# Causal multi-head attention beside a top-2 mixture-of-experts layer, with residual

A Trainium2 kernel in raw Bass, and a series of changes to it. Each change is traced through the code, then its result is given.

The kernel normalizes four batches of 512 tokens, then runs 16-head causal attention and a two-of-eight expert feed-forward on the result and adds both to the input. All engines walk one Python list, `order`, and each issues its own share of every entry in that sequence. Attention takes 16 steps of four heads: q and k are split into bfloat16 parts through DRAM, a first score pass finds row maxima, and a second pass feeds `exp1` and the product with v. Routing sorts tokens by expert into 39 blocks of 128 rows, which the `ffn` units pipeline through `xs`, `FM`, `fx`, `FH` and `hid` before `gather` and `combine` bring the rows back. Counting semaphores order everything across engines, and `link` waits order dependent instructions on the vector and Pool engines.

## The inputs

The reference program's inputs, by name, type and shape:

~~~text
L0_attn_x: float32 [4, 512, 128]
L0_attn_W_qkv: float32 [128, 384]
L0_attn_b_qkv: float32 [384]
L0_attn_W_o: float32 [128, 128]
L0_attn_b_o: float32 [128]
L0_ffn_Wg: float32 [8, 128]
L0_ffn_W1: float32 [8, 256, 128]
L0_ffn_W2: float32 [8, 256, 128]
L0_ffn_W3: float32 [8, 128, 256]
~~~

## The kernel

This version passes the check below.

~~~python
from contextlib import ExitStack
import concourse.bass as bass
from concourse import mybir
ALU = mybir.AluOpType
ACT = mybir.ActivationFunctionType
AX = mybir.AxisListType
F32 = mybir.dt.float32
BF16 = mybir.dt.bfloat16
I32 = mybir.dt.int32
U32 = mybir.dt.uint32
P = 128
HEADS = 16
DK = 8
QUAD = 4
EXPERTS = 8
TOP = 2
EPS = 1e-5
MASKED = -3.0e38
Q_PART = (0, 0, 0, 1, 1, 2)
K_PART = (0, 1, 2, 0, 1, 0)
TERM_ROWS = len(Q_PART) * DK
SHIFT_ROW = 64
SHIFT_PARTS = 3
VW = 16
ROWS = 96
CHUNKS = (((0, 0, 0),), ((1, 0, 0),), ((0, 1, 0), (0, 3, 384)), ((1, 1, 0), (1, 3, 384)), ((0, 2, 0), (1, 2, 256)))
DIAGONALS = ((0, 512, 5), (1408, 512, 2), (2304, 512, 1))
MAX_GROUPS = tuple((3, c, 1) for c in range(4)) + tuple((2, c, 1) for c in range(4)) + ((1, 0, 2), (1, 2, 2), (0, 0, 4))
NMAX = len(MAX_GROUPS)
NEXP = 2 * len(CHUNKS)
def chunk_of(c, j):
    for n, parts in enumerate(CHUNKS):
        for head, tile, col in parts:
            if (head, tile) == (c % 2, j):
                return 5 * (c // 2) + n, col
def attention_and_experts(nc, x, w_qkv, b_qkv, bqk_t, w_o, b_o, wg_t, w12_t, w3_t, out):
    B, T, D = x.shape
    F = w12_t.shape[2] // 2
    TILES = T // P
    NT = B * TILES
    QUADS = HEADS // QUAD
    STEPS = B * QUADS
    FC = F // P
    SLOTS = NT * P * TOP
    NBLK = SLOTS // P + EXPERTS - 1
    SCALE = float(DK) ** -0.5
    FIRST_FFN = 4
    assert D == P and T == 512 and HEADS * DK == D and FC == 2
    with ExitStack() as ctx:
        def sb(name, shape, dt=F32):
            return ctx.enter_context(nc.sbuf_tensor(name, shape, dt))
        def bank(name):
            return ctx.enter_context(nc.psum_tensor(name, [P, 512], F32))
        def sem(name):
            return ctx.enter_context(nc.semaphore(name))
        qk_dram = nc.dram_tensor("qk_parts_dram", [B, P, 2, 3, T], BF16).ap()
        xs_dram = nc.dram_tensor("sorted_x_dram", [NBLK * P, D], F32).ap()
        ys_dram = nc.dram_tensor("sorted_y_dram", [NBLK * P, D], F32).ap()
        OTS = QUADS + 1
        wqkv = sb("wqkv", [P, 3 * D])
        wvg = sb("wvg", [P, D + EXPERTS])
        wo = sb("wo", [P, D])
        w12 = sb("w12", [P, EXPERTS, 2 * F])
        w3 = sb("w3", [P, EXPERTS, FC, D])
        bq = sb("bq", [P, 2])
        bv_row = sb("bv_row", [P, D])
        bo_row = sb("bo_row", [P, D])
        ident = sb("ident", [P, P])
        ident_bf = sb("ident_bf", [P, P], BF16)
        ones_bf = sb("ones_bf", [P, P], BF16)
        before = sb("before", [P, P], BF16)
        future = sb("future", [P, P], BF16)
        iota_e = sb("iota_e", [P, EXPERTS])
        iota_128 = sb("iota_128", [P, NT])
        iota_blk = sb("iota_blk", [P, NBLK])
        tri_e = sb("tri_e", [P, EXPERTS, EXPERTS])
        zeros = sb("zeros", [P, 1024])
        ones_rows = sb("ones_rows", [SHIFT_PARTS, QUAD * T], BF16)
        xt = sb("xt", [P, NT, D])
        xn = sb("xn", [P, NT, D])
        xa = sb("xa", [P, NT, D])
        xnT = sb("xnT", [P, B, T])
        stats = sb("stats", [P, NT, 6])
        mv = sb("mv", [P, NT, 2])
        ve = sb("ve", [P, NT])
        sd = sb("sd", [P, NT])
        rstd = sb("rstd", [P, NT])
        nmr = sb("nmr", [P, NT])
        early = sb("early", [P, 6 * T])
        qkf = early[:, 0:4 * T].rearrange("p (n w t) -> p n w t", n=2, w=2)
        rest = early[:, 4 * T:6 * T].rearrange("p (w t) -> p w t", w=2)
        parts = sb("parts", [P, 2, 2, 3, T], BF16)
        qx = sb("qx", [P, QUADS, QUAD, T], BF16)
        kx = sb("kx", [P, QUADS, QUAD, T], BF16)
        v = sb("v", [P, B, TILES, HEADS, VW])
        nmax = sb("nmax", [P, 2, QUAD, TILES])
        nmr_rows = sb("nmr_rows", [TILES * QUAD, 2, P])
        nm_rest = sb("nm_rest", [TILES * QUAD, 2, P])
        nm_parts = sb("nm_parts", [TILES * QUAD, 2, 3, P], BF16)
        probs = sb("probs", [P, 2, NEXP * 512])
        ot = sb("ot", [P, OTS, T])
        rden = sb("rden", [P, HEADS])
        on = xnT[:, 0, :].rearrange("p (i d) -> p i d", i=TILES)
        onT = xnT[:, 1, :]
        sc = sb("sc", [P, NT, EXPERTS])
        mx = sb("mx", [P, NT, 8])
        ix = sb("ix", [P, NT, 8], U32)
        ixf = sb("ixf", [P, NT, TOP])
        onehot = sb("onehot", [P, NT * TOP, EXPERTS], BF16)
        dsc = sb("dsc", [P, NT])
        esc = sb("esc", [P, NT])
        prob = sb("prob", [P, TOP, NT])
        cnt = sb("cnt", [P, EXPERTS], BF16)
        total = sb("total", [P, EXPERTS])
        over = sb("over", [P, EXPERTS, NT])
        nblk = sb("nblk", [P, EXPERTS])
        first = sb("first", [P, EXPERTS])
        last = sb("last", [P, EXPERTS])
        first128 = sb("first128", [P, EXPERTS])
        tri_t = sb("tri_t", [P, EXPERTS, EXPERTS])
        rank = sb("rank", [P, NT * TOP, EXPERTS])
        posf = sb("posf", [P, NT * TOP])
        pos = sb("pos", [P, NT * TOP], U32)
        past = sb("past", [P, NBLK, EXPERTS])
        ebf = sb("ebf", [P, NBLK])
        eb = sb("eb", [P, NBLK], I32)
        NXS = 4
        xs = sb("xs", [P, NXS, D])
        fx = early[:, 0:3 * 512].rearrange("p (n f) -> p n f", n=3)
        th = sb("th", [P, F])
        hid = sb("hid", [P, 2, F])
        yg = w12[:, :, :].rearrange("p e (n d) -> p (e n) d", d=D)
        acc = early[:, 5 * 512:6 * 512].rearrange("p (n d) -> p n d", n=4)
        SM = [bank(f"SM{i}") for i in range(2)]
        ST = [bank(f"ST{i}") for i in range(2)]
        PO = bank("PO")
        M = bank("M")
        FH = bank("FH")
        FM = bank("FM")
        s_x = [sem(f"x_in{b}") for b in range(B)]
        s_w = sem("w_in")
        s_wf = sem("ffn_w_in")
        s_const = sem("const_done")
        s_pc = sem("pool_chain")
        s_zero = sem("zeros_done")
        s_wvg = sem("wvg_done")
        s_dc = sem("dve_chain")
        s_ve = sem("var_done")
        s_sd = sem("sd_done")
        s_rstd = sem("rstd_done")
        s_xn = sem("xn_done")
        s_acc = sem("last_batch_experts_added")
        s_m = sem("misc_written")
        s_mf = sem("misc_read")
        s_part = sem("parts_done")
        s_rest = sem("rest_done")
        s_bounce = [sem(f"parts_in_dram{b}") for b in range(B)]
        s_slot = [sem(f"qkx_in{g}") for g in range(QUADS)]
        s_shift = [sem(f"shift_in{g}") for g in range(QUADS)]
        s_fill = [sem(f"qkx_filled{g}") for g in range(QUADS)]
        s_v = sem("v_done")
        s_v1 = sem("v_ones_done")
        s_sm = sem("scores_written")
        s_max = sem("max_done")
        s_nm = sem("negmax_parts")
        s_st = sem("scoresT_written")
        s_exp = sem("exp_done")
        s_sel = sem("causal_done")
        s_po = sem("pv_written")
        s_poz = sem("pv_cleared")
        s_ot = sem("pv_read")
        s_oh = sem("onehot_done")
        s_ds = sem("score_gap_done")
        s_es = sem("score_gap_exp")
        s_rank = sem("rank_written")
        s_pos = sem("pos_done")
        s_eb = sem("block_expert_done")
        s_xz = sem("sorted_x_cleared")
        s_xs_out = sem("sorted_x_out")
        s_xs = [sem(f"block_in{i}") for i in range(NXS)]
        s_f1 = sem("ffn_mid_written")
        s_fx = sem("ffn_mid_read")
        s_fh = sem("h_written")
        s_th = sem("tanh_done")
        s_hid = sem("hidden_done")
        s_ys = [sem(f"y_out{i}") for i in range(3)]
        s_yg = [sem(f"y_in{t}") for t in range(NT)]
        s_res = sem("result_done")
        s_out = sem("out_written")
        UNITS = NBLK + 3
        AHEAD = 2
        beside = {(s, k): [] for s in range(STEPS + 3) for k in range(NMAX)}
        def put(at, *work):
            beside[at // NMAX, at % NMAX].append(work)
        for s in range(STEPS):
            if s + AHEAD < STEPS:
                put(NMAX * s + 10, "shift", s + AHEAD)
            put(NMAX * (s + 1) + 4, "pv", s)
        for b in range(B - 1):
            at = NMAX * (QUADS * (b + 1) + 1)
            for i in range(TILES):
                put(at + 1 + 2 * i, "otT", b, i)
            put(at + 9, "onT", b)
            put(at + 10, "wo", b)
        for n in range(NT * TOP):
            put(1 + n, "scatter", n)
        for u in range(UNITS):
            put(NMAX * (FIRST_FFN + u // 5) + (0, 2, 4, 6, 8)[u % 5], "ffn", u)
        done = NMAX * (FIRST_FFN + UNITS // 5 + 1)
        for t in range(NT):
            put(done + 2 * t, "gather", t)
            put(done + 2 * t + 5, "combine", t)
        order = []
        for b in range(B):
            order += [("ln", b), ("xnT", b), ("q", b), ("k", b), ("v", b, 0), ("v", b, 1)]
        order.append(("route",))
        for s in range(AHEAD):
            order += [("max1", s, k) for k in range(NMAX)] + [("shift", s)]
        for s in range(STEPS + 3):
            for k in range(NMAX):
                if s + AHEAD < STEPS:
                    order.append(("max1", s + AHEAD, k))
                if s < STEPS and k < NEXP:
                    order.append(("exp1", s, k))
                order += beside[s, k]
        order += [("otT", B - 1, i) for i in range(TILES)] + [("onT", B - 1), ("wo", B - 1)]
        MISC = ("xnT", "q", "k", "v", "shift", "otT", "onT", "wo")
        turn = {w: n for n, w in enumerate([w for w in order if w[0] in MISC])}
        def in_order(table):
            for w in order:
                if w[0] in table:
                    table[w[0]](*w[1:])
        x_v = x.rearrange("b (t p) d -> p b t d", p=P)
        out_v = out.rearrange("b (t p) d -> p (b t) d", p=P)
        block = ctx.enter_context(nc.Block())
        @block.sync
        def _(sp):
            for b in range(B):
                sp.dma_start(xt[:, TILES * b:TILES * (b + 1), :], x_v[:, b]).then_inc(s_x[b], 16)
            sp.dma_start(w12[:, :, :], w12_t).then_inc(s_wf, 16)
            sp.dma_start(w3[:, :, :, :], w3_t).then_inc(s_wf, 16)
            sp.wait_ge(s_zero, 1)
            for n in range(0, NBLK, 8):
                m = min(8, NBLK - n)
                sp.dma_start(xs_dram[n * P:(n + m) * P, :].rearrange("(p r) d -> p (r d)", p=P),
                             zeros[:, 0:m * D]).then_inc(s_xz, 16)
            def bounce(b):
                sp.wait_ge(s_rest, 2 * b + 2)
                sp.dma_start(qk_dram[b], parts[:, b % 2]).then_inc(s_bounce[b], 16)
            def quad_in(s):
                b, g = s // QUADS, s % QUADS
                if s >= QUADS:
                    sp.wait_ge(s_st, NEXP * (s - QUADS + 1))
                if g == 0:
                    sp.wait_ge(s_bounce[b], 16)
                if s >= QUADS:
                    sp.dma_start(qx[SHIFT_ROW:SHIFT_ROW + SHIFT_PARTS, g].rearrange("p c t -> p (c t)"),
                                 zeros[0:SHIFT_PARTS, :].bitcast(BF16)).then_inc(s_slot[g], 16)
                src = qk_dram[b].rearrange("(h d) w a t -> w a d h t", d=DK)
                hs = slice(QUAD * g, QUAD * (g + 1))
                for n in range(len(Q_PART)):
                    rows = slice(DK * n, DK * (n + 1))
                    sp.dma_start(qx[rows, g], src[0, Q_PART[n], :, hs]).then_inc(s_slot[g], 16)
                    sp.dma_start(kx[rows, g], src[1, K_PART[n], :, hs]).then_inc(s_slot[g], 16)
            def shift(s):
                g = s % QUADS
                sp.wait_ge(s_nm, s + 1)
                for a in range(SHIFT_PARTS):
                    sp.dma_start(qx[SHIFT_ROW + a:SHIFT_ROW + a + 1, g].rearrange("p c (i j) -> p (c i) j", j=P),
                                 nm_parts[:, s % 2, a, :]).then_inc(s_shift[g], 16)
            def block_in(n):
                if n == 0:
                    sp.wait_ge(s_xs_out, 16 * NT * TOP)
                if n >= NXS:
                    sp.wait_ge(s_f1, n - NXS + 1)
                sp.dma_start(xs[:, n % NXS, :], xs_dram[n * P:(n + 1) * P, :]).then_inc(s_xs[n % NXS], 16)
            def ffn(u):
                if u == 0:
                    for n in range(NXS - 1):
                        block_in(n)
                if u + NXS - 1 < NBLK:
                    block_in(u + NXS - 1)
                if u >= 3:
                    sp.wait_ge(s_fx, u + 1)
                    sp.dma_start(ys_dram[(u - 3) * P:(u - 2) * P, :], fx[:, u % 3, 384:512]).then_inc(s_ys[u % 3], 16)
            def parts_out(b):
                bounce(b)
                if b == 0:
                    for s in range(QUADS):
                        quad_in(s)
            def exp1(s, k):
                if k == 2 and s >= 1 and s + QUADS - 1 < STEPS:
                    quad_in(s + QUADS - 1)
            def rows_out(b):
                sp.wait_ge(s_res, TILES * (b + 1) if b < B - 1 else TILES * (B - 1) + 1)
                ts = slice(TILES * b, TILES * (b + 1))
                sp.dma_start(out_v[:, ts, :], xt[:, ts, :]).then_inc(s_out, 16)
            def combine(t):
                if t % TILES == TILES - 1 and t < NT - TILES:
                    rows_out(t // TILES)
            in_order({"k": parts_out, "shift": shift, "exp1": exp1, "ffn": ffn, "combine": combine})
            rows_out(B - 1)
            sp.wait_ge(s_out, 16 * B)
        @block.gpsimd
        def _(pool):
            n_chain = [0]
            def link(ins):
                n_chain[0] += 1
                ins.then_inc(s_pc, 1)
                pool.wait_ge(s_pc, n_chain[0])
            g = nc.gpsimd
            link(g.memset(ident[:], 0.0))
            g.affine_select(out=ident[:], in_=ident[:], compare_op=ALU.not_equal, fill=1.0, base=0,
                            pattern=[[-1, P]], channel_multiplier=1).then_inc(s_const, 1)
            def normalize(b):
                pool.wait_ge(s_x[b], 16)
                pool.wait_ge(s_rstd, b + 1)
                for t in range(TILES * b, TILES * (b + 1)):
                    ins = g.tensor_scalar(xn[:, t, :], xt[:, t, :], rstd[:, t:t + 1], nmr[:, t:t + 1], ALU.mult, ALU.add)
                ins.then_inc(s_xn, 1)
            pool.wait_ge(s_const, 1)
            g.tensor_copy(ident_bf[:], ident[:]).then_inc(s_const, 1)
            link(g.memset(future[:], 0.0))
            g.affine_select(out=future[:], in_=future[:], compare_op=ALU.is_ge, fill=MASKED, base=0,
                            pattern=[[-1, P]], channel_multiplier=1).then_inc(s_const, 1)
            def rest_of(b):
                pool.wait_ge(s_part, 2 * b + 1)
                if b:
                    pool.wait_ge(s_rest, 2 * b)
                g.tensor_tensor(rest[:, :, :], qkf[:, b % 2], parts[:, b % 2, :, 0, :], ALU.subtract).then_inc(s_rest, 1)
                pool.wait_ge(s_part, 2 * b + 2)
                g.tensor_tensor(parts[:, b % 2, :, 2, :], rest[:, :, :], parts[:, b % 2, :, 1, :],
                                ALU.subtract).then_inc(s_rest, 1)
            g.memset(v[:].rearrange("p a b c d -> p (a b c) d")[:, :, DK + 1:VW], 0.0)
            g.memset(v[:].rearrange("p a b c d -> p (a b c) d")[:, :, DK:DK + 1], 1.0).then_inc(s_v1, 1)
            link(g.memset(before[:], 1.0))
            g.affine_select(out=before[:], in_=before[:], compare_op=ALU.is_gt, fill=0.0, base=0,
                            pattern=[[1, P]], channel_multiplier=-1).then_inc(s_const, 1)
            g.iota(iota_e[:], [[1, EXPERTS]], base=0, channel_multiplier=0, allow_small_or_imprecise_dtypes=True)
            g.iota(iota_128[:], [[P, NT]], base=0, channel_multiplier=0, allow_small_or_imprecise_dtypes=True)
            g.iota(iota_blk[:], [[1, NBLK]], base=0, channel_multiplier=0, allow_small_or_imprecise_dtypes=True)
            link(g.memset(tri_e[:], 1.0))
            g.affine_select(out=tri_e[:], in_=tri_e[:], compare_op=ALU.is_gt, fill=0.0, base=0,
                            pattern=[[1, EXPERTS], [-1, EXPERTS]], channel_multiplier=0).then_inc(s_const, 1)
            def causal(s, pair):
                pool.wait_ge(s_exp, NEXP * s + 5 * (pair + 1))
                for at, _, n in DIAGONALS:
                    base = 2560 * pair + at - at % 512
                    view = probs[:, s % 2, base:base + 512 * n].rearrange("p (a b) -> p a b", b=512)[:, :, at % 512:at % 512 + P]
                    ins = g.affine_select(out=view, in_=view, compare_op=ALU.is_ge, fill=0.0, base=0,
                                          pattern=[[0, n], [1, P]], channel_multiplier=-1)
                ins.then_inc(s_sel, 1)
            def shift(s):
                r, q = nmr_rows[:, s % 2, :], nm_parts[:, s % 2]
                e = nm_rest[:, s % 2, :]
                pool.wait_ge(s_mf, turn["shift", s] + 1)
                if s >= 2:
                    pool.wait_ge(s_shift[s % QUADS - 2 if s % QUADS >= 2 else s % QUADS + 2], 48 * ((s - 2) // QUADS + 1))
                link(g.tensor_scalar(q[:, 0, :], r, 1.0, 0.0, ALU.mult, ALU.add))
                link(g.tensor_tensor(e, r, q[:, 0, :], ALU.subtract))
                link(g.tensor_scalar(q[:, 1, :], e, 1.0, 0.0, ALU.mult, ALU.add))
                g.tensor_tensor(q[:, 2, :], e, q[:, 1, :], ALU.subtract).then_inc(s_nm, 1)
            def scatter(n):
                if n == 0:
                    pool.wait_ge(s_pos, 1)
                    pool.wait_ge(s_xz, 16 * ((NBLK + 7) // 8))
                    pool.wait_ge(s_xn, B)
                g.indirect_dma_start(out=xs_dram[:, :], out_offset=bass.IndirectOffsetOnAxis(ap=pos[:, n:n + 1], axis=0),
                                     in_=xn[:, n // TOP, :], in_offset=None).then_inc(s_xs_out, 16)
            def exp1(s, k):
                if k % 5 == 4:
                    causal(s, k // 5)
            def gather(t):
                if t == 0:
                    for i in range(3):
                        pool.wait_ge(s_ys[i], 16 * len([u for u in range(3, UNITS) if u % 3 == i]))
                for c in range(TOP):
                    n = TOP * t + c
                    g.indirect_dma_start(out=yg[:, n, :], out_offset=None, in_=ys_dram[:, :],
                                         in_offset=bass.IndirectOffsetOnAxis(ap=pos[:, n:n + 1], axis=0)
                                         ).then_inc(s_yg[t], 16)
            in_order({"ln": normalize, "exp1": exp1, "shift": shift, "k": rest_of, "scatter": scatter, "gather": gather})
        @block.scalar
        def _(act):
            a = nc.scalar
            act.dma_start(wqkv[:, :], w_qkv).then_inc(s_w, 16)
            act.dma_start(bq[:, :], bqk_t).then_inc(s_w, 16)
            act.dma_start(wvg[:, D:D + EXPERTS], wg_t).then_inc(s_w, 16)
            act.dma_start(bv_row[:, :], b_qkv[2 * D:3 * D].rearrange("(a d) -> a d", a=1).to_broadcast([P, D])).then_inc(s_w, 16)
            act.dma_start(bo_row[:, :], b_o.rearrange("(a d) -> a d", a=1).to_broadcast([P, D])).then_inc(s_w, 16)
            act.dma_start(wo[:, :], w_o).then_inc(s_w, 16)
            act.wait_ge(s_zero, 2)
            zero_bf = zeros[:, :].bitcast(BF16)
            for g in range(QUADS):
                act.dma_start(qx[TERM_ROWS:ROWS, g], zero_bf[TERM_ROWS:ROWS, :]).then_inc(s_fill[g], 16)
                act.dma_start(kx[TERM_ROWS:SHIFT_ROW, g], zero_bf[TERM_ROWS:SHIFT_ROW, :]).then_inc(s_fill[g], 16)
                act.dma_start(kx[SHIFT_ROW + SHIFT_PARTS:ROWS, g], zero_bf[SHIFT_ROW + SHIFT_PARTS:ROWS, :]).then_inc(s_fill[g], 16)
                act.dma_start(kx[SHIFT_ROW:SHIFT_ROW + SHIFT_PARTS, g], ones_rows[:, :]).then_inc(s_fill[g], 16)
            def root(b):
                act.wait_ge(s_ve, b + 1)
                a.activation(sd[:, TILES * b:TILES * (b + 1)], ve[:, TILES * b:TILES * (b + 1)], ACT.Sqrt).then_inc(s_sd, 1)
            def xnT_read(b):
                act.wait_ge(s_m, turn["xnT", b] + 1)
                a.copy(xnT[:, b, :], M[:, :]).then_inc(s_mf, 1)
            def k_parts(b):
                act.wait_ge(s_mf, turn["k", b] + 1)
                if b >= 2:
                    act.wait_ge(s_bounce[b - 2], 16)
                a.copy(parts[:, b % 2, :, 0, :], qkf[:, b % 2]).then_inc(s_part, 1)
                act.wait_ge(s_rest, 2 * b + 1)
                a.copy(parts[:, b % 2, :, 1, :], rest[:, :, :]).then_inc(s_part, 1)
            def exp1(s, k):
                n = NEXP * s + k
                act.wait_ge(s_st, n + 1)
                if s >= 2 and k == 0:
                    act.wait_ge(s_po, s - 1)
                a.activation(probs[:, s % 2, 512 * k:512 * (k + 1)], ST[n % 2][:, :], ACT.Exp).then_inc(s_exp, 1)
            def pv(s):
                act.wait_ge(s_po, s + 1)
                if s >= OTS:
                    act.wait_ge(s_m, turn["otT", (s - OTS) // QUADS, TILES - 1] + 1)
                a.copy(ot[:, s % OTS, :], PO[:, :]).then_inc(s_ot, 1)
            def ffn(u):
                if u == 0:
                    act.wait_ge(s_rest, 2 * B)
                act.wait_ge(s_f1, u + 1)
                if u >= 6:
                    act.wait_ge(s_ys[u % 3], 16 * (u // 3 - 1))
                a.copy(fx[:, u % 3, :], FM[:, :]).then_inc(s_fx, 1)
                if 1 <= u <= NBLK:
                    act.wait_ge(s_fh, u)
                    if u >= 2:
                        act.wait_ge(s_hid, u - 1)
                    a.activation(th[:, :], FH[:, 0:F], ACT.Tanh, scale=0.5).then_inc(s_th, 1)
            def route():
                act.wait_ge(s_ds, 1)
                a.activation(esc[:, :], dsc[:, :], ACT.Exp).then_inc(s_es, 1)
            def onT_read(b):
                act.wait_ge(s_m, turn["onT", b] + 1)
                a.copy(onT[:, :], M[:, :]).then_inc(s_mf, 1)
            in_order({"ln": root, "xnT": xnT_read, "k": k_parts, "exp1": exp1, "pv": pv, "ffn": ffn, "route": route, "onT": onT_read})
        @block.vector
        def _(dve):
            e = nc.vector
            n_chain = [0]
            def link(ins):
                n_chain[0] += 1
                ins.then_inc(s_dc, 1)
                dve.wait_ge(s_dc, n_chain[0])
            e.memset(zeros[:], 0.0).then_inc(s_zero, 1)
            e.memset(ones_rows[:], 1.0).then_inc(s_zero, 1)
            def layer_norm(b):
                ts = slice(TILES * b, TILES * (b + 1))
                dve.wait_ge(s_x[b], 16)
                for t in range(TILES * b, TILES * (b + 1)):
                    ins = e.bn_stats(stats[:, t, :], xt[:, t, :])
                link(ins)
                for t in range(TILES * b, TILES * (b + 1)):
                    ins = e.bn_aggr(mv[:, t, :], stats[:, t, :])
                link(ins)
                e.tensor_scalar(ve[:, ts], mv[:, ts, 1], EPS, None, ALU.add).then_inc(s_ve, 1)
                dve.wait_ge(s_sd, b + 1)
                link(e.reciprocal(rstd[:, ts], sd[:, ts]))
                e.scalar_tensor_tensor(out=nmr[:, ts], in0=mv[:, ts, 0], scalar=-1.0, in1=rstd[:, ts],
                                       op0=ALU.mult, op1=ALU.mult).then_inc(s_rstd, 1)
                if b == 0:
                    dve.wait_ge(s_w, 16 * 6)
                    e.tensor_copy(wvg[:, 0:D], wqkv[:, 2 * D:3 * D]).then_inc(s_wvg, 1)
                    e.memset(ones_bf[:], 1.0)
                    e.memset(PO[:, :], 0.0).then_inc(s_poz, 1)
            def q_read(b):
                dve.wait_ge(s_m, turn["q", b] + 1)
                if b >= 2:
                    dve.wait_ge(s_rest, 2 * b - 3)
                e.tensor_scalar(qkf[:, b % 2, 0, :], M[:, :], bq[:, 0:1], SCALE, ALU.add, ALU.mult).then_inc(s_mf, 1)
            def k_read(b):
                dve.wait_ge(s_m, turn["k", b] + 1)
                e.tensor_scalar(qkf[:, b % 2, 1, :], M[:, :], bq[:, 1:2], None, ALU.add).then_inc(s_mf, 1)
            def v_read(b, half):
                dve.wait_ge(s_m, turn["v", b, half] + 1)
                m = M[:, :].rearrange("p (t c) -> p t c", t=2)
                for i in range(2):
                    t = 2 * half + i
                    e.tensor_tensor(v[:, b, t, :, 0:DK], m[:, i, 0:D].rearrange("p (h d) -> p h d", d=DK),
                                    bv_row[:, :].rearrange("p (h d) -> p h d", d=DK), ALU.add).then_inc(s_v, 1)
                t = TILES * b + 2 * half
                e.tensor_copy(sc[:, t:t + 2, :], m[:, :, D:D + EXPERTS]).then_inc(s_mf, 1)
            def max1(s, k):
                n = NMAX * s + k
                i, c, heads = MAX_GROUPS[k]
                dve.wait_ge(s_sm, n + 1)
                if k == 0 and s >= 2:
                    dve.wait_ge(s_m, turn["shift", s - 2] + 1)
                w = P * (i + 1)
                e.tensor_reduce(nmax[:, s % 2, c:c + heads, i], SM[n % 2][:, 0:heads * w].rearrange("p (c w) -> p c w", w=w),
                                AX.X, ALU.max, negate=True).then_inc(s_max, 1)
            def shift(s):
                dve.wait_ge(s_m, turn["shift", s] + 1)
                if s >= 2:
                    dve.wait_ge(s_nm, s - 1)
                e.tensor_copy(nmr_rows[:, s % 2, :], M[0:TILES * QUAD, 0:P]).then_inc(s_mf, 1)
            def otT(b, i):
                dve.wait_ge(s_m, turn["otT", b, i] + 1)
                m = M[:, :].rearrange("p (h r) -> p h r", r=32)
                link(e.reciprocal(rden[:, :], m[:, :, DK]))
                if b:
                    dve.wait_ge(s_m, turn["onT", b - 1] + 1)
                e.tensor_tensor(on[:, i, :].rearrange("p (h d) -> p h d", d=DK), m[:, :, 0:DK],
                                rden[:, :, None].to_broadcast([P, HEADS, DK]), ALU.mult).then_inc(s_mf, 1)
            def wo_read(b):
                dve.wait_ge(s_m, turn["wo", b] + 1)
                ts = slice(TILES * b, TILES * (b + 1))
                m = M[:, :].rearrange("p (t d) -> p t d", d=D)
                if b == B - 1:
                    dve.wait_ge(s_res, NT - TILES)
                    dve.wait_ge(s_acc, TILES)
                    e.tensor_tensor(xt[:, ts, :], m, xa[:, ts, :], ALU.add).then_inc(s_res, 1)
                else:
                    e.tensor_tensor(xa[:, ts, :], m, xa[:, ts, :], ALU.add).then_inc(s_mf, 1)
            def combine(t):
                dve.wait_ge(s_yg[t], 16 * TOP)
                link(e.scalar_tensor_tensor(out=acc[:, t % 4, :], in0=yg[:, TOP * t, :], scalar=prob[:, 0, t:t + 1],
                                            in1=xa[:, t, :], op0=ALU.mult, op1=ALU.add))
                last_batch = t >= NT - TILES
                e.scalar_tensor_tensor(out=(xa if last_batch else xt)[:, t, :], in0=yg[:, TOP * t + 1, :],
                                       scalar=prob[:, 1, t:t + 1], in1=acc[:, t % 4, :], op0=ALU.mult,
                                       op1=ALU.add).then_inc(s_acc if last_batch else s_res, 1)
            def ffn(u):
                if 1 <= u <= NBLK:
                    n = u - 1
                    dve.wait_ge(s_th, u)
                    link(e.scalar_tensor_tensor(out=th[:, :], in0=th[:, :], scalar=1.0, in1=FH[:, 0:F],
                                                op0=ALU.add, op1=ALU.mult))
                    if n >= 2:
                        dve.wait_ge(s_f1, n + 1)
                    e.scalar_tensor_tensor(out=hid[:, n % 2, :], in0=th[:, :], scalar=0.5, in1=FH[:, F:2 * F],
                                           op0=ALU.mult, op1=ALU.mult).then_inc(s_hid, 1)
            def route():
                dve.wait_ge(s_const, 5)
                dve.wait_ge(s_mf, turn["v", B - 1, 1] + 1)
                e.tensor_tensor(xa[:, :, :], xt[:, :, :], bo_row[:, None, :].to_broadcast([P, NT, D]), ALU.add)
                for t in range(NT):
                    ins = e.max(mx[:, t, :], sc[:, t, :])
                link(ins)
                e.tensor_tensor(dsc[:, :], mx[:, :, 1], mx[:, :, 0], ALU.subtract).then_inc(s_ds, 1)
                for t in range(NT):
                    ins = e.max_index(ix[:, t, :], mx[:, t, :], sc[:, t, :])
                link(ins)
                link(e.tensor_copy(ixf[:, :, :], ix[:, :, 0:TOP]))
                oh = onehot[:, :, :]
                e.tensor_tensor(oh, ixf[:, :, :].rearrange("p t k -> p (t k)")[:, :, None].to_broadcast([P, NT * TOP, EXPERTS]),
                                iota_e[:, None, :].to_broadcast([P, NT * TOP, EXPERTS]), ALU.is_equal).then_inc(s_oh, 1)
                dve.wait_ge(s_oh, 1)
                with nc.allow_low_precision(reason="counts up to 32 are exact"):
                    e.tensor_reduce(cnt[:, :], oh.rearrange("p n e -> p e n"), AX.X, ALU.add).then_inc(s_oh, 1)
                dve.wait_ge(s_es, 1)
                link(e.tensor_scalar(dsc[:, :], esc[:, :], 1.0, None, ALU.add))
                link(e.reciprocal(prob[:, 0, :], dsc[:, :]))
                e.tensor_tensor(prob[:, 1, :], prob[:, 0, :], esc[:, :], ALU.mult)
                dve.wait_ge(s_rank, 1)
                link(e.tensor_copy(total[:, :], FH[:, NT * TOP * EXPERTS:NT * TOP * EXPERTS + EXPERTS]))
                link(e.tensor_tensor(over[:, :, :], total[:, :, None].to_broadcast([P, EXPERTS, NT]),
                                     iota_128[:, None, :].to_broadcast([P, EXPERTS, NT]), ALU.is_gt))
                link(e.tensor_reduce(nblk[:, :], over[:, :, :], AX.X, ALU.add))
                link(e.tensor_tensor(tri_t[:, :, :], tri_e[:, :, :], nblk[:, None, :].to_broadcast([P, EXPERTS, EXPERTS]), ALU.mult))
                link(e.tensor_reduce(first[:, :], tri_t[:, :, :], AX.X, ALU.add))
                e.tensor_tensor(last[:, :], first[:, :], nblk[:, :], ALU.add)
                link(e.tensor_scalar(first128[:, :], first[:, :], float(P), None, ALU.mult))
                link(e.tensor_tensor(rank[:, :, :], FH[:, 0:NT * TOP * EXPERTS].rearrange("p (n e) -> p n e", e=EXPERTS),
                                     first128[:, None, :].to_broadcast([P, NT * TOP, EXPERTS]), ALU.add))
                link(e.tensor_tensor(rank[:, :, :], rank[:, :, :], oh, ALU.mult))
                link(e.tensor_reduce(posf[:, :], rank[:, :, :], AX.X, ALU.add))
                e.tensor_copy(pos[:, :], posf[:, :]).then_inc(s_pos, 1)
                link(e.tensor_tensor(past[:, :, :], iota_blk[:, :, None].to_broadcast([P, NBLK, EXPERTS]),
                                     last[:, None, :].to_broadcast([P, NBLK, EXPERTS]), ALU.is_ge))
                link(e.tensor_reduce(ebf[:, :], past[:, :, :], AX.X, ALU.add))
                e.tensor_scalar(eb[:, :], ebf[:, :], float(EXPERTS - 1), None, ALU.min).then_inc(s_eb, 1)
            in_order({"ln": layer_norm, "combine": combine, "q": q_read, "k": k_read, "v": v_read, "max1": max1, "shift": shift, "otT": otT, "wo": wo_read,
                      "ffn": ffn, "route": route})
        @block.tensor
        def _(pe):
            t_ = nc.tensor
            def my_turn(*w):
                if turn[w] > 0:
                    pe.wait_ge(s_mf, turn[w])
            def xnT_(b):
                my_turn("xnT", b)
                if b == 0:
                    pe.wait_ge(s_const, 1)
                pe.wait_ge(s_xn, b + 1)
                for i in range(TILES):
                    ins = t_.transpose(M[:, P * i:P * (i + 1)], xn[:, TILES * b + i, :], ident[:, :])
                ins.then_inc(s_m, 1)
            def q_(b):
                my_turn("q", b)
                if b == 0:
                    pe.wait_ge(s_w, 16 * 6)
                t_.matmul(M[:, :], wqkv[:, 0:D], xnT[:, b, :], start=True, stop=True).then_inc(s_m, 1)
            def k_(b):
                my_turn("k", b)
                t_.matmul(M[:, :], wqkv[:, D:2 * D], xnT[:, b, :], start=True, stop=True).then_inc(s_m, 1)
            def v_(b, half):
                my_turn("v", b, half)
                if b == 0:
                    pe.wait_ge(s_wvg, 1)
                for i in range(2):
                    t = 2 * half + i
                    ins = t_.matmul(M[:, 256 * i:256 * i + D + EXPERTS], xnT[:, b, P * t:P * (t + 1)], wvg[:, :],
                                    start=True, stop=True)
                ins.then_inc(s_m, 1)
            def max1(s, k):
                n = NMAX * s + k
                g = s % QUADS
                if k == 0:
                    pe.wait_ge(s_slot[g], (16 * 12 if s < QUADS else 16 * 12 + 16 * 13 * (s // QUADS)))
                if k == 0 and s < QUADS:
                    pe.wait_ge(s_fill[g], 64)
                if n == 0:
                    pe.wait_ge(s_const, 3)
                if n >= 2:
                    pe.wait_ge(s_max, n - 1)
                i, c0, heads = MAX_GROUPS[k]
                w = P * (i + 1)
                bank = SM[n % 2]
                for c in range(heads):
                    t_.matmul(bank[:, w * c:w * (c + 1)], qx[0:ROWS, g, c0 + c, P * i:P * (i + 1)],
                              kx[0:ROWS, g, c0 + c, 0:w], start=(c == 0), stop=False, skip_group_check=True)
                for c in range(heads):
                    at = w * c + P * i
                    ins = t_.matmul(bank[:, at:at + P], ident_bf[:, :], future[:, :], start=False, stop=(c == heads - 1),
                                    skip_group_check=True)
                ins.then_inc(s_sm, 1)
            def shift(s):
                my_turn("shift", s)
                pe.wait_ge(s_max, NMAX * (s + 1))
                t_.transpose(M[0:TILES * QUAD, 0:P], nmax[:, s % 2, :, :].rearrange("p c i -> p (c i)"),
                             ident[:, :]).then_inc(s_m, 1)
            def exp1(s, k):
                n = NEXP * s + k
                g = s % QUADS
                if k == 0:
                    pe.wait_ge(s_shift[g], 48 * (s // QUADS + 1))
                if n >= 2:
                    pe.wait_ge(s_exp, n - 1)
                for m, (c, j, at) in enumerate(CHUNKS[k % 5]):
                    h = 2 * (k // 5) + c
                    w = T - P * j
                    ins = t_.matmul(ST[n % 2][:, at:at + w], kx[0:ROWS, g, h, P * j:P * (j + 1)],
                                    qx[0:ROWS, g, h, P * j:T], start=(m == 0), stop=True, skip_group_check=True)
                ins.then_inc(s_st, 1)
            def pv(s):
                b, g = s // QUADS, s % QUADS
                pe.wait_ge(s_sel, 2 * (s + 1))
                if s >= 1:
                    pe.wait_ge(s_ot, s)
                if g == 0:
                    pe.wait_ge(s_v, TILES * (b + 1))
                if s == 0:
                    pe.wait_ge(s_v1, 1)
                    pe.wait_ge(s_poz, 1)
                for j in range(TILES):
                    w = T - P * j
                    for c in range(QUAD):
                        n, at = chunk_of(c, j)
                        o = 512 * n + at
                        ins = t_.matmul(PO[32 * c:32 * c + VW, P * j:T], v[:, b, j, QUAD * g + c, :],
                                        probs[:, s % 2, o:o + w], start=(j == 0), stop=(j == TILES - 1))
                ins.then_inc(s_po, 1)
            def otT(b, i):
                my_turn("otT", b, i)
                pe.wait_ge(s_ot, QUADS * (b + 1))
                for g in range(QUADS):
                    ins = t_.transpose(M[:, P * g:P * (g + 1)], ot[:, (QUADS * b + g) % OTS, P * i:P * (i + 1)], ident[:, :])
                ins.then_inc(s_m, 1)
            def onT_(b):
                my_turn("onT", b)
                for i in range(TILES):
                    ins = t_.transpose(M[:, P * i:P * (i + 1)], on[:, i, :], ident[:, :])
                ins.then_inc(s_m, 1)
            def wo_(b):
                my_turn("wo", b)
                for i in range(TILES):
                    ins = t_.matmul(M[:, D * i:D * (i + 1)], onT[:, P * i:P * (i + 1)], wo[:, :], start=True, stop=True)
                ins.then_inc(s_m, 1)
            def route():
                pe.wait_ge(s_oh, 2)
                N = NT * TOP
                oh = onehot[:, :, :].rearrange("p n e -> p (n e)")
                t_.matmul(FH[:, 0:N * EXPERTS], before[:, :], oh, start=True, stop=False, skip_group_check=True)
                for d in range(1, N):
                    t_.matmul(FH[:, d * EXPERTS:N * EXPERTS], ones_bf[:, :], oh[:, 0:(N - d) * EXPERTS],
                              start=False, stop=(d == N - 1), skip_group_check=True)
                t_.matmul(FH[:, N * EXPERTS:(N + 1) * EXPERTS], ones_bf[:, :], cnt[:, :],
                          start=False, stop=True, skip_group_check=True).then_inc(s_rank, 1)
            def ffn(u):
                if u == 0:
                    pe.wait_ge(s_eb, 1)
                    pe.wait_ge(s_wf, 32)
                if u >= 1:
                    pe.wait_ge(s_fx, u)
                if u < NBLK:
                    pe.wait_ge(s_xs[u % NXS], 16 * (u // NXS + 1))
                src = xs[:, u % NXS, :]
                if u < NBLK:
                    ins = t_.transpose(FM[:, 0:P], src, ident[:, :])
                if 2 <= u < NBLK + 2:
                    pe.wait_ge(s_hid, u - 1)
                    h = hid[:, (u - 2) % 2, :]
                    for c in range(FC):
                        ins = t_.transpose(FM[:, P * (c + 1):P * (c + 2)], h[:, P * c:P * (c + 1)], ident[:, :])
                elif u < 2:
                    for c in range(FC):
                        ins = t_.transpose(FM[:, P * (c + 1):P * (c + 2)], src, ident[:, :])
                if u >= 3:
                    e3 = t_.value_load(eb[0:1, u - 3:u - 2], min_val=0, max_val=EXPERTS - 1)
                    for c in range(FC):
                        ins = t_.matmul(FM[:, 384:512], fx[:, (u - 1) % 3, P * (c + 1):P * (c + 2)],
                                        w3[:, bass.ds(e3, 1), c, :], start=(c == 0), stop=(c == FC - 1), skip_group_check=True)
                else:
                    ins = t_.transpose(FM[:, 384:512], src, ident[:, :])
                ins.then_inc(s_f1, 1)
                if 1 <= u <= NBLK:
                    e1 = t_.value_load(eb[0:1, u - 1:u], min_val=0, max_val=EXPERTS - 1)
                    if u >= 2:
                        pe.wait_ge(s_hid, u - 1)
                    t_.matmul(FH[:, :], fx[:, (u - 1) % 3, 0:P], w12[:, bass.ds(e1, 1), :], start=True, stop=True).then_inc(s_fh, 1)
            in_order({"xnT": xnT_, "q": q_, "k": k_, "v": v_, "max1": max1, "shift": shift, "exp1": exp1, "pv": pv,
                      "otT": otT, "onT": onT_, "wo": wo_, "route": route, "ffn": ffn})
_OUTS = [((4, 512, 128), 'float32')]
def kernel(**inputs):
    import numpy as _np
    import concourse.bacc as _bacc
    from concourse import mybir as _mybir
    from concourse.bass_utils import run_bass_kernel_spmd as _run
    a = {k: _np.asarray(t) for k, t in inputs.items()}
    E, F, D = a['L0_ffn_W1'].shape
    w12 = _np.concatenate([a['L0_ffn_W1'], a['L0_ffn_W2']], axis=1).transpose(2, 0, 1)
    w3 = a['L0_ffn_W3'].transpose(2, 0, 1).reshape(F // 128, 128, E, D).transpose(1, 2, 0, 3)
    laid = {
        'x': a['L0_attn_x'], 'w_qkv': a['L0_attn_W_qkv'], 'b_qkv': a['L0_attn_b_qkv'],
        'bqk_t': a['L0_attn_b_qkv'][:2 * D].reshape(2, D).T, 'w_o': a['L0_attn_W_o'],
        'b_o': a['L0_attn_b_o'], 'wg_t': a['L0_ffn_Wg'].T, 'w12_t': w12, 'w3_t': w3,
    }
    nc = _bacc.Bacc("TRN2", target_bir_lowering=False, num_devices=1)
    arrays, args = {}, []
    for name, t in laid.items():
        t = _np.ascontiguousarray(t)
        arrays[f"in_{name}_dram"] = t
        args.append(nc.dram_tensor(f"in_{name}_dram", t.shape, _mybir.dt.from_np(t.dtype), kind="ExternalInput").ap())
    for i, (shape, dtype) in enumerate(_OUTS):
        dt = _mybir.dt.from_np(_np.dtype(dtype))
        args.append(nc.dram_tensor(f"out_{i}_dram", shape, dt, kind="ExternalOutput").ap())
    attention_and_experts(nc, *args)
    r = _run(nc, [arrays], core_ids=[0])
    got = tuple(r.results[0][f"out_{i}_dram"] for i in range(len(_OUTS)))
    return got[0]
~~~

## The check

Each version is built for the chip and then run in the instruction-level simulator with its race detector on. The run must end, and the outputs must be finite and agree with the reference within bounds. A version can fail by a data race (a PSUM bank conflict among them), a semaphore race, a deadlock, NaN or inf, wrong values, a read of memory that it has not written, or a refusal by the build. The simulator fills memory that was never written with NaN and refuses most reads of bytes that still belong to an earlier tile.

## Change 1, to the kernel above

~~~diff
--- before.py
+++ after.py
@@ -100,8 +100,8 @@
         probs = sb("probs", [P, 2, NEXP * 512])
         ot = sb("ot", [P, OTS, T])
         rden = sb("rden", [P, HEADS])
-        on = xnT[:, 0, :].rearrange("p (i d) -> p i d", i=TILES)
-        onT = xnT[:, 1, :]
+        on = sb("on", [P, TILES, D])
+        onT = sb("onT", [P, TILES * P])
         sc = sb("sc", [P, NT, EXPERTS])
         mx = sb("mx", [P, NT, 8])
         ix = sb("ix", [P, NT, 8], U32)
@@ -184,7 +184,7 @@
         s_th = sem("tanh_done")
         s_hid = sem("hidden_done")
         s_ys = [sem(f"y_out{i}") for i in range(3)]
-        s_yg = [sem(f"y_in{t}") for t in range(NT)]
+        s_yg = [sem(f"y_in{i}") for i in range(4)]
         s_res = sem("result_done")
         s_out = sem("out_written")
         UNITS = NBLK + 3
@@ -378,7 +378,7 @@
                     n = TOP * t + c
                     g.indirect_dma_start(out=yg[:, n, :], out_offset=None, in_=ys_dram[:, :],
                                          in_offset=bass.IndirectOffsetOnAxis(ap=pos[:, n:n + 1], axis=0)
-                                         ).then_inc(s_yg[t], 16)
+                                         ).then_inc(s_yg[t % 4], 16)
             in_order({"ln": normalize, "exp1": exp1, "shift": shift, "k": rest_of, "scatter": scatter, "gather": gather})
         @block.scalar
         def _(act):
@@ -518,7 +518,7 @@
                 else:
                     e.tensor_tensor(xa[:, ts, :], m, xa[:, ts, :], ALU.add).then_inc(s_mf, 1)
             def combine(t):
-                dve.wait_ge(s_yg[t], 16 * TOP)
+                dve.wait_ge(s_yg[t % 4], 16 * TOP * (t // 4 + 1))
                 link(e.scalar_tensor_tensor(out=acc[:, t % 4, :], in0=yg[:, TOP * t, :], scalar=prob[:, 0, t:t + 1],
                                             in1=xa[:, t, :], op0=ALU.mult, op1=ALU.add))
                 last_batch = t >= NT - TILES
~~~

The change gives `on` and `onT` buffers of their own instead of views of `xnT`, and replaces the per-tile `s_yg` semaphores with four that tiles share by `t % 4`. Two things are to be checked: whether all `sb` allocations together still fit in an SBUF partition, and whether each `s_yg[t % 4]` count that `combine` awaits can be reached only after both gathers of tile `t` have landed.

`on` takes 4 × 128 × 4 = 2,048 bytes per partition and `onT` another 2,048. With B = 4, F = 256 and NBLK = 39, the other allocations take 38,436 bytes from `wqkv` to `ones_rows`, 33,536 from `xt` to `nmr`, 77,440 from `early` to `nm_parts`, 51,264 for `probs`, `ot` and `rden`, and 6,216 from `sc` to `eb`. That is 206,892, or 210,988 with the two new buffers.

The Trainium skill's page "SBUF — State Buffer" gives 224 KiB per partition less 16 KiB of DMA scratch, about 212,800 bytes. So about 1,800 remain, and the next allocation, `xs = sb("xs", [P, NXS, D])`, needs 2,048. It cannot be placed, and `th` and `hid` still follow.

Each `gather(t)` posts 2 × 16 = 32 on `s_yg[t % 4]`, and `gather(4)` does not wait for `combine(0)`, so its increments can help to fill the 32 that `combine(0)` awaits. This second fault belongs to the running kernel; allocation stops the build before anything runs.

Verdict: the build refuses it.

Result: the version was refused by the build.

~~~text
AssertionError: ran out of SBUF while allocating tensor xs (dt.float32[128, 4, 128]); need 2048B, have 1796B (base=227548, top=229344)
  line 753, in kernel: attention_and_experts(nc, *args)
  line 128, in attention_and_experts: xs = sb("xs", [P, NXS, D])
  line 51, in sb: return ctx.enter_context(nc.sbuf_tensor(name, shape, dt))
~~~

## Change 2, to the kernel above

~~~diff
--- before.py
+++ after.py
@@ -112,7 +112,9 @@
         prob = sb("prob", [P, TOP, NT])
         cnt = sb("cnt", [P, EXPERTS], BF16)
         total = sb("total", [P, EXPERTS])
-        over = sb("over", [P, EXPERTS, NT])
+        over = probs[:, 1, 0:EXPERTS * NT].rearrange("p (e t) -> p e t", t=NT)
+        rank = probs[:, 1, 512:512 + NT * TOP * EXPERTS].rearrange("p (n e) -> p n e", e=EXPERTS)
+        past = probs[:, 1, 1024:1024 + NBLK * EXPERTS].rearrange("p (n e) -> p n e", e=EXPERTS)
         nblk = sb("nblk", [P, EXPERTS])
         first = sb("first", [P, EXPERTS])
         last = sb("last", [P, EXPERTS])
@@ -128,7 +130,7 @@
         xs = sb("xs", [P, NXS, D])
         fx = early[:, 0:3 * 512].rearrange("p (n f) -> p n f", n=3)
         th = sb("th", [P, F])
-        hid = sb("hid", [P, 2, F])
+        hid = sb("hid", [P, 3, F])
         yg = w12[:, :, :].rearrange("p e (n d) -> p (e n) d", d=D)
         acc = early[:, 5 * 512:6 * 512].rearrange("p (n d) -> p n d", n=4)
         SM = [bank(f"SM{i}") for i in range(2)]
@@ -187,7 +189,7 @@
         s_yg = [sem(f"y_in{t}") for t in range(NT)]
         s_res = sem("result_done")
         s_out = sem("out_written")
-        UNITS = NBLK + 3
+        UNITS = NBLK + 4
         AHEAD = 2
         beside = {(s, k): [] for s in range(STEPS + 3) for k in range(NMAX)}
         def put(at, *work):
@@ -280,9 +282,9 @@
                         block_in(n)
                 if u + NXS - 1 < NBLK:
                     block_in(u + NXS - 1)
-                if u >= 3:
+                if u >= 4:
                     sp.wait_ge(s_fx, u + 1)
-                    sp.dma_start(ys_dram[(u - 3) * P:(u - 2) * P, :], fx[:, u % 3, 384:512]).then_inc(s_ys[u % 3], 16)
+                    sp.dma_start(ys_dram[(u - 4) * P:(u - 3) * P, :], fx[:, u % 3, 384:512]).then_inc(s_ys[u % 3], 16)
             def parts_out(b):
                 bounce(b)
                 if b == 0:
@@ -373,7 +375,7 @@
             def gather(t):
                 if t == 0:
                     for i in range(3):
-                        pool.wait_ge(s_ys[i], 16 * len([u for u in range(3, UNITS) if u % 3 == i]))
+                        pool.wait_ge(s_ys[i], 16 * len([u for u in range(4, UNITS) if u % 3 == i]))
                 for c in range(TOP):
                     n = TOP * t + c
                     g.indirect_dma_start(out=yg[:, n, :], out_offset=None, in_=ys_dram[:, :],
@@ -424,8 +426,8 @@
                 if u == 0:
                     act.wait_ge(s_rest, 2 * B)
                 act.wait_ge(s_f1, u + 1)
-                if u >= 6:
-                    act.wait_ge(s_ys[u % 3], 16 * (u // 3 - 1))
+                if u >= 7:
+                    act.wait_ge(s_ys[u % 3], 16 * len(range(4 + (u - 4) % 3, u, 3)))
                 a.copy(fx[:, u % 3, :], FM[:, :]).then_inc(s_fx, 1)
                 if 1 <= u <= NBLK:
                     act.wait_ge(s_fh, u)
@@ -531,9 +533,9 @@
                     dve.wait_ge(s_th, u)
                     link(e.scalar_tensor_tensor(out=th[:, :], in0=th[:, :], scalar=1.0, in1=FH[:, 0:F],
                                                 op0=ALU.add, op1=ALU.mult))
-                    if n >= 2:
+                    if n >= 3:
                         dve.wait_ge(s_f1, n + 1)
-                    e.scalar_tensor_tensor(out=hid[:, n % 2, :], in0=th[:, :], scalar=0.5, in1=FH[:, F:2 * F],
+                    e.scalar_tensor_tensor(out=hid[:, n % 3, :], in0=th[:, :], scalar=0.5, in1=FH[:, F:2 * F],
                                            op0=ALU.mult, op1=ALU.mult).then_inc(s_hid, 1)
             def route():
                 dve.wait_ge(s_const, 5)
@@ -692,27 +694,27 @@
                               start=False, stop=(d == N - 1), skip_group_check=True)
                 t_.matmul(FH[:, N * EXPERTS:(N + 1) * EXPERTS], ones_bf[:, :], cnt[:, :],
                           start=False, stop=True, skip_group_check=True).then_inc(s_rank, 1)
+            expert = {}
             def ffn(u):
                 if u == 0:
                     pe.wait_ge(s_eb, 1)
                     pe.wait_ge(s_wf, 32)
                 if u >= 1:
                     pe.wait_ge(s_fx, u)
+                src = xs[:, u % NXS, :]
                 if u < NBLK:
                     pe.wait_ge(s_xs[u % NXS], 16 * (u // NXS + 1))
-                src = xs[:, u % NXS, :]
-                if u < NBLK:
                     ins = t_.transpose(FM[:, 0:P], src, ident[:, :])
-                if 2 <= u < NBLK + 2:
-                    pe.wait_ge(s_hid, u - 1)
-                    h = hid[:, (u - 2) % 2, :]
+                if 3 <= u < NBLK + 3:
+                    pe.wait_ge(s_hid, u - 2)
+                    h = hid[:, u % 3, :]
                     for c in range(FC):
                         ins = t_.transpose(FM[:, P * (c + 1):P * (c + 2)], h[:, P * c:P * (c + 1)], ident[:, :])
-                elif u < 2:
+                elif u < 3:
                     for c in range(FC):
                         ins = t_.transpose(FM[:, P * (c + 1):P * (c + 2)], src, ident[:, :])
-                if u >= 3:
-                    e3 = t_.value_load(eb[0:1, u - 3:u - 2], min_val=0, max_val=EXPERTS - 1)
+                if u >= 4:
+                    e3 = expert.pop(u - 4)
                     for c in range(FC):
                         ins = t_.matmul(FM[:, 384:512], fx[:, (u - 1) % 3, P * (c + 1):P * (c + 2)],
                                         w3[:, bass.ds(e3, 1), c, :], start=(c == 0), stop=(c == FC - 1), skip_group_check=True)
@@ -720,10 +722,12 @@
                     ins = t_.transpose(FM[:, 384:512], src, ident[:, :])
                 ins.then_inc(s_f1, 1)
                 if 1 <= u <= NBLK:
-                    e1 = t_.value_load(eb[0:1, u - 1:u], min_val=0, max_val=EXPERTS - 1)
                     if u >= 2:
                         pe.wait_ge(s_hid, u - 1)
-                    t_.matmul(FH[:, :], fx[:, (u - 1) % 3, 0:P], w12[:, bass.ds(e1, 1), :], start=True, stop=True).then_inc(s_fh, 1)
+                    t_.matmul(FH[:, :], fx[:, (u - 1) % 3, 0:P], w12[:, bass.ds(expert[u - 1], 1), :],
+                              start=True, stop=True).then_inc(s_fh, 1)
+                if u < NBLK:
+                    expert[u] = t_.value_load(eb[0:1, u:u + 1], min_val=0, max_val=EXPERTS - 1)
             in_order({"xnT": xnT_, "q": q_, "k": k_, "v": v_, "max1": max1, "shift": shift, "exp1": exp1, "pv": pv,
                       "otT": otT, "onT": onT_, "wo": wo_, "route": route, "ffn": ffn})
 _OUTS = [((4, 512, 128), 'float32')]
~~~

The change adds a unit to the `ffn` pipeline with a third `hid` slot, loads each expert index once, and defines `over`, `rank` and `past` as views of `probs`. Two things are to be checked: whether the waits on `s_hid`, `s_f1` and `s_ys` protect each `hid` and `fx` slot until its last read, and whether all `sb` allocations, later `rank` and `past` included, fit in a partition.

Vector `ffn(n + 1)` writes block n to `hid[:, n % 3, :]`, and tensor `ffn(n + 3)` reads `hid[:, u % 3, :]`, the same slot, after `s_hid` reaches n + 1. The slot's former block n − 3 was read at unit n, and the writer awaits `s_f1` >= n + 1, posted by that unit's last instruction into `FM`. Matmuls complete in program order, as the Trainium skill's "TensorE: Matmul & The Clock Gate" states, so the read is over.

In `fx`, unit u replaces unit u − 3, which TensorE last read at unit u − 2, before unit u's `s_f1`. Unit 3 is never stored; from unit 7 the scalar wait counts every earlier store of that residue, 16 at units 7 to 9 and 32 at unit 10. `gather` awaits 13 stores per semaphore, all 39.

The kernel's buffers total 212,012 bytes; `over` frees 512 and `hid` adds 1,024, giving 212,524 of about 212,800. `rank` and `past` are rebound to their `sb` buffers. Both uses of `over` are linked before vector `shift(1)`, on which `exp1(1, 0)` depends.

Verdict: it passes the check.

Result: the version passed the check.

## Change 3, on top of change 2

~~~diff
--- before.py
+++ after.py
@@ -120,10 +120,8 @@
         last = sb("last", [P, EXPERTS])
         first128 = sb("first128", [P, EXPERTS])
         tri_t = sb("tri_t", [P, EXPERTS, EXPERTS])
-        rank = sb("rank", [P, NT * TOP, EXPERTS])
         posf = sb("posf", [P, NT * TOP])
         pos = sb("pos", [P, NT * TOP], U32)
-        past = sb("past", [P, NBLK, EXPERTS])
         ebf = sb("ebf", [P, NBLK])
         eb = sb("eb", [P, NBLK], I32)
         NXS = 4
~~~

The change removes the separate `rank` and `past` allocations, so that `route` uses the views of `probs[:, 1]` defined under those names. Two things are to be checked: whether the column ranges of `over`, `rank` and `past` are disjoint and match the shapes `route` uses, and whether every access to them in `route` completes before `exp1` first writes `probs[:, 1]`.

`probs[:, 1]` has 10 × 512 = 5,120 columns. `over` takes columns 0 to 127 as [P, 8, 16], `rank` takes 512 to 767 as [P, 32, 8], and `past`, with NBLK = 39, takes 1024 to 1335 as [P, 39, 8]. The ranges are disjoint, and the shapes are those of the operands that `route` combines with them.

In `route` the write of `over` and its reduction into `nblk`, the two writes of `rank` and its reduction into `posf`, and the write of `past` and its reduction into `ebf` are all passed to `link`. Each posts `s_dc`, and the vector engine waits for it before going on.

The first write of `probs[:, 1]` outside `route` is scalar `exp1(1, 0)`, which awaits `s_st` >= 11. Tensor `exp1(1, 0)` posts that after `s_shift[1]` >= 48; sync starts those three DMAs after `s_nm` >= 2; Pool `shift(1)` posts that after the `s_mf` increment of vector `shift(1)`. That call stands behind `route` on the vector engine, so all the scratch use is finished first.

Verdict: it passes the check.

Result: the version passed the check.

## Change 4, on top of change 3

~~~diff
--- before.py
+++ after.py
@@ -531,9 +531,9 @@
                     dve.wait_ge(s_th, u)
                     link(e.scalar_tensor_tensor(out=th[:, :], in0=th[:, :], scalar=1.0, in1=FH[:, 0:F],
                                                 op0=ALU.add, op1=ALU.mult))
-                    if n >= 3:
+                    if n >= 2:
                         dve.wait_ge(s_f1, n + 1)
-                    e.scalar_tensor_tensor(out=hid[:, n % 3, :], in0=th[:, :], scalar=0.5, in1=FH[:, F:2 * F],
+                    e.scalar_tensor_tensor(out=hid[:, n % 2, :], in0=th[:, :], scalar=0.5, in1=FH[:, F:2 * F],
                                            op0=ALU.mult, op1=ALU.mult).then_inc(s_hid, 1)
             def route():
                 dve.wait_ge(s_const, 5)
~~~

The change makes the vector `ffn` write `hid` at slot `n % 2` instead of `n % 3`, and start its `s_f1` wait at `n >= 2`. Two things are to be checked: whether the `s_f1` wait for `n + 1` covers the last read of the slot being overwritten, and whether `hid[:, u % 3, :]` in the tensor `ffn` holds block `u - 3` when it is transposed.

Vector `ffn(n + 1)` now puts blocks 0 and 2 in slot 0 and blocks 1 and 3 in slot 1. Its wait for `s_f1` >= n + 1 covers unit n, whereas block n − 2 is read at unit n + 1. The same call also awaits `s_th` >= n + 1, and the scalar engine issues that tanh behind its own `act.wait_ge(s_f1, u + 1)`, a count of n + 2. So block 2 enters slot 0 after unit 3 and block 3 enters slot 1 after unit 4. Units 3 and 4 read blocks 0 and 1.

Tensor `ffn(5)` needs block 2 and reads `hid[:, 5 % 3, :]`, slot 2. Its wait for `s_hid` >= 3 is met, but block 2 lies in slot 0, and no instruction ever writes slot 2. The two transposes carry the simulator's NaN into `FM[:, 128:384]`, 256 of 512 columns, which the scalar copy reads.

Unit 6 would also read slot 0 unordered with block 4's write, but it first awaits `s_fx` >= 6, posted by that very copy.

Verdict: it produces NaN or inf.

Result: the version produced NaN or inf.

~~~text
NonfiniteError: FM has 32768 nan elements, 50%
~~~

## Change 5, to the kernel above

~~~diff
--- before.py
+++ after.py
@@ -184,7 +184,7 @@
         s_th = sem("tanh_done")
         s_hid = sem("hidden_done")
         s_ys = [sem(f"y_out{i}") for i in range(3)]
-        s_yg = [sem(f"y_in{t}") for t in range(NT)]
+        s_yg = [sem(f"y_in{i}") for i in range(4)]
         s_res = sem("result_done")
         s_out = sem("out_written")
         UNITS = NBLK + 3
@@ -378,7 +378,7 @@
                     n = TOP * t + c
                     g.indirect_dma_start(out=yg[:, n, :], out_offset=None, in_=ys_dram[:, :],
                                          in_offset=bass.IndirectOffsetOnAxis(ap=pos[:, n:n + 1], axis=0)
-                                         ).then_inc(s_yg[t], 16)
+                                         ).then_inc(s_yg[t % 4], 16)
             in_order({"ln": normalize, "exp1": exp1, "shift": shift, "k": rest_of, "scatter": scatter, "gather": gather})
         @block.scalar
         def _(act):
@@ -518,7 +518,7 @@
                 else:
                     e.tensor_tensor(xa[:, ts, :], m, xa[:, ts, :], ALU.add).then_inc(s_mf, 1)
             def combine(t):
-                dve.wait_ge(s_yg[t], 16 * TOP)
+                dve.wait_ge(s_yg[t % 4], 16 * TOP * (t // 4 + 1))
                 link(e.scalar_tensor_tensor(out=acc[:, t % 4, :], in0=yg[:, TOP * t, :], scalar=prob[:, 0, t:t + 1],
                                             in1=xa[:, t, :], op0=ALU.mult, op1=ALU.add))
                 last_batch = t >= NT - TILES
~~~

The change replaces the per-tile `s_yg` semaphores with four that tiles share by `t % 4`, and makes `combine` wait for a cumulative count. Two things are to be checked: whether the count `16 * TOP * (t // 4 + 1)` equals the increments posted through tile `t`, and whether no increment from `gather(t + 4)` can arrive on `s_yg[t % 4]` before both gathers of tile `t` have landed.

Every `gather(t)` issues two DMAs of 16 each on `s_yg[t % 4]`. The tiles up to t that share the semaphore therefore post 32 × (t // 4 + 1): 32 through tile 0 and 64 through tile 4 on `s_yg[0]`. The awaited count equals the sum of the increments.

With UNITS = 42, `done` is 143, so `gather(0)` stands at position 143, `combine(0)` at 148 and `gather(4)` at 151. Between the two gathers the Pool queue holds `gather(1)` to `gather(3)` and `causal(13, 0)`, whose wait is `s_exp` >= 135. That count comes from `exp1(13, 4)`, which stands ahead of `combine(0)` in `order`. Nothing makes `gather(4)` wait for tile 0 to land or for `combine(0)` to pass.

Both tiles' DMAs can thus be in flight on `s_yg[0]`. The Trainium skill's "DMA: Bandwidth & Descriptors" says each engine posts its own +1 and a later DMA's early completions can fill the count. The wait for 32 in `combine(0)` can pass on increments of tile 4 while part of tile 0's `yg` rows is missing.

Verdict: it fails with a semaphore race.

Result: the version failed with a semaphore race.

~~~text
SemaphoreRace: DVE (I-2582) waits for semaphore $167 y_in0 >= 32, which can be met by Pool (I-927) (incremented it to 16), Pool (I-930) (incremented it to 32) and also by Pool (I-955) (incremented it to 48), Pool (I-958) (incremented it to 64): on hardware the wait may pass after either.
~~~
